# Four of the 26 embedding tables moved from the one-hot matmul path to indirect row gathers on GpSimd with VectorE pooling, and the index split re-sequenced with semaphores

A Trainium2 kernel in raw Bass, reviewed for correctness before it was run.

## The reference

~~~python
import numpy as np
import jax
import jax.numpy as jnp
def _softmax(x, axis=-1):
    return jax.nn.softmax(x, axis=axis)
def _gelu(x):
    return jax.nn.gelu(x, approximate=True)
def _silu(x):
    return jax.nn.silu(x)
def _sigmoid(x):
    return jax.nn.sigmoid(x)
def _layernorm(x, axis=-1, eps=1e-05):
    m = jnp.mean(x, axis=axis, keepdims=True)
    v = jnp.var(x, axis=axis, keepdims=True)
    return (x - m) / jnp.sqrt(v + eps)
def _scatter_add(tgt, idx, src, axis=0):
    return tgt.at[idx].add(src)
def _segment_sum(src, seg, n):
    return jax.ops.segment_sum(src, seg, n)
kernel_name = 'mk_rec_standalone_d1_rec_r8_f362c4'
def setup_inputs(seed: int=0):
    np.random.seed(seed)
    _w = jnp.asarray
    def _rec_inputs():
        import jax
        import jax.numpy as jnp
        _rk = jax.random.key(seed)
        r_dense_features = -0.000520686 + 1.00062 * jax.random.normal(jax.random.fold_in(_rk, 1), (512, 512), jnp.float32)
        r_sparse_features = jax.random.randint(jax.random.fold_in(_rk, 2), (26, 512, 50), 0, 12500, jnp.int32)
        return (r_dense_features, r_sparse_features)
    r_dense_features, r_sparse_features = _rec_inputs()
    def _L0_rec_setup():
        import jax, jax.numpy as jnp
        import numpy as np
        NUM_TABLES = 26
        NUM_EMB = 12500
        EMB_DIM = 64
        DENSE_DIM = 512
        BATCH = 512
        BAG = 50
        HIDDEN_OUT = 512
        def _mlp(x, w1, b1, w2, b2):
            h = jax.nn.relu(x @ w1.T + b1)
            return jax.nn.relu(h @ w2.T + b2)
        key = jax.random.key(seed)
        ks = jax.random.split(key, 12)
        dense_features = jax.random.normal(ks[0], (BATCH, DENSE_DIM), dtype=jnp.float32)
        sparse_features = jax.random.randint(ks[1], (NUM_TABLES, BATCH, BAG), 0, NUM_EMB, dtype=jnp.int64)
        emb_tables = jax.random.normal(ks[2], (NUM_TABLES, NUM_EMB, EMB_DIM), dtype=jnp.float32) * 0.01
        d_w1 = jax.random.normal(ks[3], (DENSE_DIM, DENSE_DIM), dtype=jnp.float32) * (1.0 / np.sqrt(DENSE_DIM))
        d_b1 = jnp.zeros((DENSE_DIM,), dtype=jnp.float32)
        d_w2 = jax.random.normal(ks[4], (EMB_DIM, DENSE_DIM), dtype=jnp.float32) * (1.0 / np.sqrt(DENSE_DIM))
        d_b2 = jnp.zeros((EMB_DIM,), dtype=jnp.float32)
        feat_dim = EMB_DIM * NUM_TABLES + EMB_DIM
        o_w1 = jax.random.normal(ks[5], (HIDDEN_OUT, feat_dim), dtype=jnp.float32) * (1.0 / np.sqrt(feat_dim))
        o_b1 = jnp.zeros((HIDDEN_OUT,), dtype=jnp.float32)
        o_w2 = jax.random.normal(ks[6], (1, HIDDEN_OUT), dtype=jnp.float32) * (1.0 / np.sqrt(HIDDEN_OUT))
        o_b2 = jnp.zeros((1,), dtype=jnp.float32)
        return dict(dense_features=dense_features, sparse_features=sparse_features, emb_tables=emb_tables, d_w1=d_w1, d_b1=d_b1, d_w2=d_w2, d_b2=d_b2, o_w1=o_w1, o_b1=o_b1, o_w2=o_w2, o_b2=o_b2)
    _L0_rec_all = _L0_rec_setup()
    _L0_rec_in = {k: v for k, v in _L0_rec_all.items() if k in ('emb_tables', 'd_w1', 'd_b1', 'd_w2', 'd_b2', 'o_w1', 'o_b1', 'o_w2', 'o_b2')}
    del _L0_rec_all
    return {'r_dense_features': r_dense_features, 'r_sparse_features': r_sparse_features, 'L0_rec_emb_tables': _L0_rec_in['emb_tables'], 'L0_rec_d_w1': _L0_rec_in['d_w1'], 'L0_rec_d_b1': _L0_rec_in['d_b1'], 'L0_rec_d_w2': _L0_rec_in['d_w2'], 'L0_rec_d_b2': _L0_rec_in['d_b2'], 'L0_rec_o_w1': _L0_rec_in['o_w1'], 'L0_rec_o_b1': _L0_rec_in['o_b1'], 'L0_rec_o_w2': _L0_rec_in['o_w2'], 'L0_rec_o_b2': _L0_rec_in['o_b2']}
def reference(r_dense_features, r_sparse_features, L0_rec_emb_tables, L0_rec_d_w1, L0_rec_d_b1, L0_rec_d_w2, L0_rec_d_b2, L0_rec_o_w1, L0_rec_o_b1, L0_rec_o_w2, L0_rec_o_b2):
    import jax
    import jax.numpy as jnp
    def _L0_rec_ref(dense_features, sparse_features, emb_tables, d_w1, d_b1, d_w2, d_b2, o_w1, o_b1, o_w2, o_b2):
        import jax, jax.numpy as jnp
        import numpy as np
        NUM_TABLES = 26
        NUM_EMB = 12500
        EMB_DIM = 64
        DENSE_DIM = 512
        BATCH = 512
        BAG = 50
        HIDDEN_OUT = 512
        def _mlp(x, w1, b1, w2, b2):
            h = jax.nn.relu(x @ w1.T + b1)
            return jax.nn.relu(h @ w2.T + b2)
        dense_x = _mlp(dense_features, d_w1, d_b1, d_w2, d_b2)
        pooled = jax.vmap(lambda tbl, idx: jnp.take(tbl, idx, axis=0).sum(axis=1))(emb_tables, sparse_features)
        B = dense_features.shape[0]
        emb_x = jnp.transpose(pooled, (1, 0, 2)).reshape(B, -1)
        features = jnp.concatenate([dense_x, emb_x], axis=1)
        logits = _mlp(features, o_w1, o_b1, o_w2, o_b2)
        return logits
    y = _L0_rec_ref(r_dense_features, r_sparse_features, L0_rec_emb_tables, L0_rec_d_w1, L0_rec_d_b1, L0_rec_d_w2, L0_rec_d_b2, L0_rec_o_w1, L0_rec_o_b1, L0_rec_o_w2, L0_rec_o_b2)
    return y
_drawn_inputs = setup_inputs
def setup_inputs(seed=0):
    import zlib
    import numpy as np
    out = dict(_drawn_inputs(seed))
    spreads = {'L0_rec_d_b1': (0.0, 0.1), 'L0_rec_d_b2': (0.0, 0.1), 'L0_rec_o_b1': (0.0, 0.1)}
    factors = {}
    for name, (base, spread) in spreads.items():
        noise = np.random.default_rng([zlib.crc32(name.encode()), seed]).standard_normal(out[name].shape)
        drawn = base * np.exp(spread * noise) if base else spread * noise
        out[name] = jnp.asarray(drawn.astype(out[name].dtype))
    for name, factor in factors.items():
        out[name] = (out[name] * factor).astype(out[name].dtype)
    return out
~~~

## The kernel before

This version passed the check below.

~~~python
from contextlib import ExitStack
import concourse.bass as bass
from concourse import mybir
def embedding_bag_mlp_program(nc, dense_T, bag_index, tables, d_w1T, d_b1, d_w2T, d_b2,
                              o_w1T, o_b1, o_w2T, o_b2, logits):
    fp32, bf16 = mybir.dt.float32, mybir.dt.bfloat16
    ALU = mybir.AluOpType
    ACT = mybir.ActivationFunctionType
    AX = mybir.AxisListType
    P = 128
    T, V, E = tables.shape
    DD, B = dense_T.shape
    HID = o_w1T.shape[1]
    BAG = 50
    ROWS = -(-V // P)
    LAST = V - (P - 1) * ROWS
    HALF = P // 2
    SLOT = P
    NSLOT = B // SLOT
    PAIRS = SLOT // 2
    GROUP = 512 // ROWS
    CHUNK = 2 * GROUP
    GROUPS = [(q, min(GROUP, PAIRS - q)) for q in range(0, PAIRS, GROUP)]
    CHUNKS = [(q, min(CHUNK, PAIRS - q)) for q in range(0, PAIRS, CHUNK)]
    NC, NG = len(CHUNKS), len(GROUPS)
    AHEAD = 2
    PIECES = 7
    PW = ROWS // PIECES * E
    PIECE_AT = {(1, 1): 0, (1, 4): 1, (2, 0): 2, (2, 3): 3, (2, 5): 4, (3, 1): 5, (3, 4): 6}
    MAGIC = 1.5 * 2.0 ** 23
    KD, KH, KF = DD // P, HID // P, T * E // P
    assert ROWS % PIECES == 0 and T % 2 == 0 and NSLOT % 2 == 0 and NSLOT * NC % 2 == 0
    assert NSLOT * NG % 2 == 0 and BAG <= HALF
    ctx = ExitStack()
    with ctx:
        def sb(name, shape, dt):
            return ctx.enter_context(nc.sbuf_tensor(name, shape, dt))
        def pb(name, shape, dt=fp32):
            return ctx.enter_context(nc.psum_tensor(name, shape, dt))
        def sem(name):
            return ctx.enter_context(nc.semaphore(name))
        tab = [sb(f"table{i}", [P, ROWS * E], fp32) for i in range(2)]
        res = [sb(f"residual{i}", [P, ROWS * E], fp32) for i in range(2)]
        counts = [sb(f"counts{i}", [P, SLOT * ROWS], bf16) for i in range(2)]
        oh_hi = [sb(f"onehot_hi{i}", [P, CHUNK, P], bf16) for i in range(2)]
        oh_lo = [sb(f"onehot_lo{i}", [P, CHUNK, ROWS], bf16) for i in range(2)]
        pooled = sb("pooled", [P, NSLOT * T * E], fp32)
        idx = [sb(f"bag_index{i}", [P, B // 2], fp32) for i in range(2)]
        hi2 = [sb(f"hi_twice{i}", [P, B // 2, 2], bf16) for i in range(2)]
        lo2 = [sb(f"lo_twice{i}", [P, B // 2, 2], bf16) for i in range(2)]
        quot, hi_f = (sb(n, [P, B // 2], fp32) for n in ("quotient", "hi_float"))
        inv_rows = sb("inverse_rows", [P, 1], fp32)
        ramp = sb("ramp", [P, P], bf16)
        ident = sb("ident", [P, P], fp32)
        part_sum = [sb(f"part_sum{i}", [P, E], fp32) for i in range(2)]
        dense_x = sb("dense_x", [E, B], fp32)
        b_d1 = sb("bias_d1", [P, KH], fp32)
        b_d2 = sb("bias_d2", [E, 1], fp32)
        b_o1 = sb("bias_o1", [P, KH], fp32)
        b_o2 = sb("bias_o2", [1, 1], fp32)
        w_o2 = sb("weight_o2", [P, KH], fp32)
        out_row = hi_f[0:1, :], quot[0:1, :]
        parts = [x[:, :].bitcast(bf16) for x in tab]
        parts_h = [x.rearrange("p (w h) -> p w h", h=2) for x in parts]
        res_h = [x[:, :].bitcast(bf16).rearrange("p (w h) -> p w h", h=2) for x in res]
        pooled_s = pooled[:, :].rearrange("p (s f) -> p s f", s=NSLOT)
        xT = res[1][:, 0:KD * B].rearrange("p (k n) -> p k n", k=KD)
        w_d1 = res[1][:, KD * B:KD * (B + HID)].rearrange("p (k n) -> p k n", k=KD)
        w_d2 = res[1][:, KD * (B + HID):KD * (B + HID) + KH * E].rearrange("p (k n) -> p k n", k=KH)
        h_d = pooled[:, 0:KH * B].rearrange("p (k n) -> p k n", k=KH)
        KW = (ROWS * E) // HID
        w_a = tab[0][:, 0:KW * HID].rearrange("p (k n) -> p k n", k=KW)
        w_b = res[0][:, 0:(KF - KW) * HID].rearrange("p (k n) -> p k n", k=KF - KW)
        w_dense = res[0][0:E, (KF - KW) * HID:(KF - KW + 1) * HID]
        h_o = res[1][:, 0:KH * B].rearrange("p (k n) -> p k n", k=KH)
        KC = (KF + 1) // 2
        feat = [counts[k // KC][:, :].bitcast(fp32)[:, (k % KC) * B:(k % KC + 1) * B] for k in range(KF)]
        w_feat = [w_a[:, k, :] if k < KW else w_b[:, k - KW, :] for k in range(KF)]
        ps_cnt = [pb(f"ps_counts{i}", [P, 2, 512]) for i in range(2)]
        ps_acc = [pb(f"ps_pooled{i}", [P, 512]) for i in range(2)]
        ps_mlp = [pb(f"ps_mlp{i}", [P, 512]) for i in range(2)]
        constants = sem("constants")
        tails_zero = sem("tails_zero")
        table_loaded = [sem(f"table_loaded{i}") for i in range(2)]
        index_loaded = [sem(f"index_loaded{i}") for i in range(2)]
        index_split = sem("index_split")
        onehot_ready = sem("onehot_ready")
        group_ready = sem("group_ready")
        counts_ready = sem("counts_ready")
        residual_ready = sem("residual_ready")
        parts_ready = sem("parts_ready")
        slot_done = sem("slot_done")
        reduced = sem("reduced")
        acc_free = sem("acc_free")
        dense_loaded = sem("dense_loaded")
        weights_loaded = sem("weights_loaded")
        mlp_ready = sem("mlp_ready")
        mlp_used = sem("mlp_used")
        feat_ready = sem("feat_ready")
        feat_used = [sem(f"feat_used{i}") for i in range(2)]
        out_stored = sem("out_stored")
        GT, CT = NSLOT * NG, NSLOT * NC
        LOADS = 3 * 16
        LOOPS = T // 2 - 1
        def groups_before(s, c):
            return s * NG + min(2 * c, NG)
        block = ctx.enter_context(nc.Block())
        @block.sync
        def _(sp):
            def load_table(t, i):
                for p0, p1 in ((0, 112), (112, P - 1)):
                    sp.dma_start(tab[i][p0:p1, :],
                                 tables[t, p0 * ROWS:p1 * ROWS, :].rearrange("(p r) e -> p (r e)", r=ROWS)
                                 ).then_inc(table_loaded[i], 16)
                sp.dma_start(tab[i][P - 1:P, 0:LAST * E],
                             tables[t, (P - 1) * ROWS:V, :].rearrange("(p r) e -> p (r e)", p=1)
                             ).then_inc(table_loaded[i], 16)
            sp.wait_ge(tails_zero, 2)
            load_table(0, 0)
            with nc.allow_non_contiguous_dma(reason="bias columns, once"):
                for dst, src in ((xT, dense_T.rearrange("(k p) n -> p k n", p=P)),
                                 (w_d1, d_w1T.rearrange("(k p) n -> p k n", p=P)),
                                 (w_d2, d_w2T.rearrange("(k p) n -> p k n", p=P)),
                                 (b_d1[:, :], d_b1.rearrange("(k p) -> p k", p=P)),
                                 (b_d2[:, :], d_b2.rearrange("(p n) -> p n", n=1)),
                                 (b_o1[:, :], o_b1.rearrange("(k p) -> p k", p=P)),
                                 (b_o2[:, :], o_b2.rearrange("(p n) -> p n", n=1)),
                                 (w_o2[:, :], o_w2T.rearrange("(k p) n -> p (k n)", p=P))):
                    sp.dma_start(dst, src).then_inc(dense_loaded, 16)
            load_table(1, 1)
            with sp.Fori(0, LOOPS) as u:
                sp.wait_ge(slot_done, u * (2 * NSLOT) + NSLOT)
                load_table(u * 2 + 2, 0)
                sp.wait_ge(slot_done, u * (2 * NSLOT) + 2 * NSLOT)
                load_table(u * 2 + 3, 1)
            sp.wait_ge(slot_done, (T - 1) * NSLOT)
            for dst, src in ((w_a, o_w1T[E:E + KW * P, :].rearrange("(k p) n -> p k n", p=P)),
                             (w_b, o_w1T[E + KW * P:, :].rearrange("(k p) n -> p k n", p=P)),
                             (w_dense, o_w1T[0:E, :])):
                sp.dma_start(dst, src).then_inc(weights_loaded, 16)
            sp.wait_ge(mlp_used, 2 * KH + 3)
            for h in range(2):
                sp.dma_start(logits[h * (B // 2):(h + 1) * (B // 2), :].rearrange("b n -> n b"), out_row[h]
                             ).then_inc(out_stored, 16)
            sp.wait_ge(out_stored, 32)
        @block.gpsimd
        def _(pool):
            nc.gpsimd.iota(ramp[:, :], pattern=[[1, P]], base=0, channel_multiplier=0,
                           allow_small_or_imprecise_dtypes=True).then_inc(constants, 1)
            nc.gpsimd.memset(ident[:, :], 0.0).then_inc(constants, 1)
            pool.wait_ge(constants, 2)
            nc.gpsimd.affine_select(out=ident[:, :], in_=ident[:, :], compare_op=ALU.not_equal, fill=1.0,
                                    base=0, pattern=[[-1, P]], channel_multiplier=1).then_inc(constants, 1)
            nc.gpsimd.memset(inv_rows[:, :], 1.0 / ROWS)
            pool.drain()
            def load_index(t, i):
                pool.dma_start(idx[i][:, :], bag_index[t, :, :]).then_inc(index_loaded[i], 16)
            def split_index(t, i, turn, load):
                two = [P, B // 2, 2]
                pool.wait_ge(index_loaded[i], turn * 16 + 16)
                nc.gpsimd.tensor_tensor(quot[:, :], idx[i][:, :], inv_rows[:, :].broadcast_to([P, B // 2]), ALU.mult)
                pool.drain()
                nc.gpsimd.tensor_scalar(hi_f[:, :], quot[:, :], -(ROWS - 1) / (2.0 * ROWS), None, ALU.add)
                pool.drain()
                nc.gpsimd.tensor_scalar(quot[:, :], hi_f[:, :], MAGIC, None, ALU.add)
                pool.drain()
                nc.gpsimd.tensor_scalar(hi_f[:, :], quot[:, :], -MAGIC, None, ALU.add)
                pool.drain()
                nc.gpsimd.tensor_scalar(quot[:, :], hi_f[:, :], -float(ROWS), None, ALU.mult)
                pool.drain()
                if not (isinstance(t, int) and t < 2):
                    pool.wait_ge(onehot_ready, t * CT - CT)
                nc.gpsimd.tensor_tensor(lo2[i][:, :, :], idx[i][:, :].unsqueeze(2).broadcast_to(two),
                                        quot[:, :].unsqueeze(2).broadcast_to(two), ALU.add
                                        ).then_inc(index_split, 1)
                nc.gpsimd.tensor_copy(hi2[i][:, :, :], hi_f[:, :].unsqueeze(2).broadcast_to(two)
                                      ).then_inc(index_split, 1)
                pool.drain()
                if load:
                    load_index(t + 2, i)
            load_index(0, 0)
            load_index(1, 1)
            split_index(0, 0, 0, True)
            split_index(1, 1, 0, True)
            with pool.Fori(1, LOOPS) as u:
                split_index(u * 2, 0, u, True)
                split_index(u * 2 + 1, 1, u, True)
            split_index(T - 2, 0, LOOPS, False)
            split_index(T - 1, 1, LOOPS, False)
        @block.vector
        def _(dve):
            def onehots(t, i, n):
                k, c = divmod(n, NC)
                q0, m = CHUNKS[c]
                if n == 0:
                    dve.wait_ge(index_split, t * 2 + 2)
                if n >= 2 or not isinstance(t, int) or t >= 1:
                    dve.wait_ge(group_ready, t * GT + groups_before(*divmod(n - 1, NC)))
                col = k * PAIRS + q0
                for dst, src, w in ((oh_hi[n % 2], hi2[i], P), (oh_lo[n % 2], lo2[i], ROWS)):
                    shape = [P, m, w // 2, 2]
                    last = nc.vector.tensor_tensor(
                        dst[:, 0:m, :].rearrange("p m (w two) -> p m w two", two=2),
                        src[:, col:col + m, :].unsqueeze(2).broadcast_to(shape),
                        ramp[:, 0:w].rearrange("p (w two) -> p w two", two=2).unsqueeze(1).broadcast_to(shape),
                        ALU.is_equal)
                last.then_inc(onehot_ready, 1)
            def residual(t, i, x, turn):
                if x == 0:
                    dve.wait_ge(table_loaded[i], turn * LOADS + LOADS)
                w = slice(x * PW, (x + 1) * PW)
                nc.vector.tensor_tensor(res[i][:, w], tab[i][:, w], parts_h[i][:, w, 1], ALU.subtract
                                        ).then_inc(residual_ready, 1)
            def last_part(t, i, x):
                w = slice(x * PW, (x + 1) * PW)
                dve.wait_ge(residual_ready, t * PIECES + x + 1)
                nc.vector.tensor_tensor(parts_h[i][:, w, 0], res[i][:, w], res_h[i][:, w, 1], ALU.subtract
                                        ).then_inc(parts_ready, 1)
            def pool_slot(t, k):
                s = t * NSLOT + k
                acc = ps_acc[k % 2]
                dve.wait_ge(slot_done, s + 1)
                nc.vector.tensor_reduce(part_sum[k % 2][:, :], acc[:, 0:2 * E].rearrange("p (e h) -> p e h", h=2),
                                        AX.X, ALU.add).then_inc(reduced, 1)
                dve.wait_ge(reduced, s + 1)
                nc.vector.tensor_tensor(pooled_s[:, k, bass.ds(t * E, E)], part_sum[k % 2][:, :], acc[:, 2 * E:3 * E],
                                        ALU.add).then_inc(acc_free, 1)
            def table(t, i, turn_next, last):
                for k in range(NSLOT):
                    for p in range(NC):
                        n = (k + 1) * NC + AHEAD + p
                        x = None if last else PIECE_AT.get((k, p))
                        if x is not None:
                            residual(t + 1, 1 - i, x, turn_next)
                        if n < CT:
                            onehots(t, i, n)
                        elif not last:
                            onehots(t + 1, 1 - i, n - CT)
                        if x is not None:
                            last_part(t + 1, 1 - i, x)
                    pool_slot(t, k)
            nc.vector.memset(part_sum[0][:, :], 0.0).then_inc(acc_free, 2)
            for i in range(2):
                nc.vector.memset(tab[i][96:P, LAST * E:], 0.0).then_inc(tails_zero, 1)
            dve.wait_ge(constants, 1)
            for n in range(NC + AHEAD):
                onehots(0, 0, n)
                if n >= AHEAD:
                    residual(0, 0, n - AHEAD, 0)
                    last_part(0, 0, n - AHEAD)
            dve.wait_ge(mlp_used, KH + 1)
            with dve.Fori(0, LOOPS) as u:
                table(u * 2, 0, u, False)
                table(u * 2 + 1, 1, u + 1, False)
            table(T - 2, 0, LOOPS, False)
            table(T - 1, 1, None, True)
            for k in range(1, KF, 2):
                dve.wait_ge(feat_ready, k + 1)
                nc.vector.tensor_copy(feat[k], ps_mlp[1][:, :]).then_inc(feat_used[1], 1)
        @block.scalar
        def _(act):
            def copy_counts(t, n):
                k, g = divmod(n, NG)
                q0, m = GROUPS[g]
                out = counts[k % 2][:, :].rearrange("p (h x) -> p h x", h=2)
                act.wait_ge(group_ready, t * GT + n + 1)
                nc.scalar.activation(out[:, :, q0 * ROWS:(q0 + m) * ROWS], ps_cnt[n % 2][:, :, 0:m * ROWS],
                                     ACT.Copy).then_inc(counts_ready, 1)
            def relu(dst, ps, bias, n):
                act.wait_ge(mlp_ready, n)
                nc.scalar.activation(dst, ps, ACT.Relu, bias=bias).then_inc(mlp_used, 1)
            def table(t, last):
                for n in range(NG, GT):
                    copy_counts(t, n)
                if not last:
                    for n in range(NG):
                        copy_counts(t + 1, n)
            for n in range(NG):
                copy_counts(0, n)
            act.wait_ge(dense_loaded, 8 * 16)
            for m in range(KH):
                relu(h_d[:, m, :], ps_mlp[m % 2][:, :], b_d1[:, m:m + 1], m + 1)
            relu(dense_x[:, :], ps_mlp[KH % 2][0:E, :], b_d2[:, :], KH + 1)
            with act.Fori(0, LOOPS) as u:
                table(u * 2, False)
                table(u * 2 + 1, False)
            table(T - 2, False)
            table(T - 1, True)
            for k in range(0, KF, 2):
                act.wait_ge(feat_ready, k + 1)
                nc.scalar.activation(feat[k], ps_mlp[0][:, :], ACT.Copy).then_inc(feat_used[0], 1)
            for m in range(KH):
                relu(h_o[:, m, :], ps_mlp[m % 2][:, :], b_o1[:, m:m + 1], KH + 1 + m + 1)
            for h in range(2):
                relu(out_row[h], ps_mlp[KH % 2][0:1, h * (B // 2):(h + 1) * (B // 2)], b_o2[:, :], 2 * KH + 2)
        @block.tensor
        def _(pe):
            def count_group(t, n):
                k, g = divmod(n, NG)
                q0, m = GROUPS[g]
                c = g // 2
                ch = k * NC + c
                pe.wait_ge(onehot_ready, t * CT + ch + 1)
                if n >= 2 or not isinstance(t, int) or t >= 1:
                    pe.wait_ge(counts_ready, t * GT + n - 1)
                for q in range(m):
                    for h in range(2):
                        j = slice(h * HALF, h * HALF + BAG)
                        x = q0 + q - CHUNKS[c][0]
                        last = nc.tensor.matmul(ps_cnt[n % 2][:, h, q * ROWS:(q + 1) * ROWS],
                                                oh_hi[ch % 2][j, x, :], oh_lo[ch % 2][j, x, :],
                                                start=True, stop=True)
                last.then_inc(group_ready, 1)
            def accumulate(t, i, k, l0, l1):
                acc = ps_acc[k % 2]
                cnt = counts[k % 2][:, :].rearrange("p (b l) -> p b l", l=ROWS)
                if l0 == 0:
                    if k == 0:
                        pe.wait_ge(parts_ready, t * PIECES + PIECES)
                    pe.wait_ge(counts_ready, t * GT + (k + 1) * NG)
                    pe.wait_ge(acc_free, t * NSLOT + k + 1)
                for l in range(l0, l1):
                    e = slice(l * E, (l + 1) * E)
                    nc.tensor.matmul(acc[:, 0:2 * E], cnt[:, :, l], parts[i][:, 2 * l * E:2 * (l + 1) * E],
                                     start=(l == 0), stop=(l == ROWS - 1), skip_group_check=True)
                    last = nc.tensor.matmul(acc[:, 2 * E:3 * E], cnt[:, :, l], res_h[i][:, e, 1],
                                            start=False, stop=(l == ROWS - 1), skip_group_check=True)
                if l1 == ROWS:
                    last.then_inc(slot_done, 1)
            def table(t, i, last):
                for k in range(NSLOT):
                    for g in range(NG):
                        n = (k + 1) * NG + g
                        if n < GT:
                            count_group(t, n)
                        elif not last:
                            count_group(t + 1, n - GT)
                        accumulate(t, i, k, g * ROWS // NG, (g + 1) * ROWS // NG)
            def layer(ps, lhs, rhs, n):
                if n >= 3:
                    pe.wait_ge(mlp_used, n - 2)
                for k, (a, b) in enumerate(zip(lhs, rhs)):
                    last = nc.tensor.matmul(ps, a, b, start=(k == 0), stop=(k == len(lhs) - 1))
                last.then_inc(mlp_ready, 1)
            for n in range(NG):
                count_group(0, n)
            pe.wait_ge(dense_loaded, 8 * 16)
            for m in range(KH):
                layer(ps_mlp[m % 2][:, :], [w_d1[:, k, m * P:(m + 1) * P] for k in range(KD)],
                      [xT[:, k, :] for k in range(KD)], m + 1)
            pe.wait_ge(mlp_used, KH)
            layer(ps_mlp[KH % 2][0:E, :], [w_d2[:, k, :] for k in range(KH)],
                  [h_d[:, k, :] for k in range(KH)], KH + 1)
            with pe.Fori(0, LOOPS) as u:
                table(u * 2, 0, False)
                table(u * 2 + 1, 1, False)
            table(T - 2, 0, False)
            table(T - 1, 1, True)
            pe.wait_ge(acc_free, T * NSLOT + 2)
            pe.wait_ge(constants, 3)
            pe.wait_ge(mlp_used, KH + 1)
            for k in range(KF):
                if k >= 2:
                    pe.wait_ge(feat_used[k % 2], k // 2)
                for s in range(NSLOT):
                    last = nc.tensor.transpose(ps_mlp[k % 2][:, s * P:(s + 1) * P],
                                               pooled_s[:, s, k * P:(k + 1) * P], ident[:, :])
                last.then_inc(feat_ready, 1)
            pe.wait_ge(weights_loaded, 3 * 16)
            pe.wait_ge(feat_used[0], (KF + 1) // 2)
            pe.wait_ge(feat_used[1], KF // 2)
            for m in range(KH):
                c = slice(m * P, (m + 1) * P)
                layer(ps_mlp[m % 2][:, :], [w_dense[:, c]] + [w[:, c] for w in w_feat],
                      [dense_x[:, :]] + feat, KH + 1 + m + 1)
            pe.wait_ge(mlp_used, 2 * KH + 1)
            layer(ps_mlp[KH % 2][0:1, :], [w_o2[:, k:k + 1] for k in range(KH)],
                  [h_o[:, k, :] for k in range(KH)], 2 * KH + 2)
def kernel(r_dense_features, r_sparse_features, L0_rec_emb_tables, L0_rec_d_w1, L0_rec_d_b1, L0_rec_d_w2,
           L0_rec_d_b2, L0_rec_o_w1, L0_rec_o_b1, L0_rec_o_w2, L0_rec_o_b2):
    import concourse.bacc as bacc
    import numpy as np
    from concourse.bass_utils import run_bass_kernel_spmd
    a = np.asarray
    sparse = a(r_sparse_features)
    tables, batch, bag = sparse.shape
    by_pair = sparse.reshape(tables, batch // 128, 2, 64, bag).transpose(0, 2, 4, 1, 3)
    by_pair = np.pad(by_pair, ((0, 0), (0, 0), (0, 64 - bag), (0, 0), (0, 0)))
    arrays = {
        "dense_T": a(r_dense_features).T,
        "bag_index": by_pair.reshape(tables, 128, batch // 2),
        "tables": a(L0_rec_emb_tables),
        "d_w1T": a(L0_rec_d_w1).T,
        "d_b1": a(L0_rec_d_b1),
        "d_w2T": a(L0_rec_d_w2).T,
        "d_b2": a(L0_rec_d_b2),
        "o_w1T": a(L0_rec_o_w1).T,
        "o_b1": a(L0_rec_o_b1),
        "o_w2T": a(L0_rec_o_w2).T,
        "o_b2": a(L0_rec_o_b2),
    }
    arrays = {n: np.ascontiguousarray(x) for n, x in arrays.items()}
    nc = bacc.Bacc("TRN2", target_bir_lowering=False, num_devices=1)
    args = [nc.dram_tensor(n, x.shape, mybir.dt.from_np(x.dtype), kind="ExternalInput").ap()
            for n, x in arrays.items()]
    out = nc.dram_tensor("logits", (batch, 1), mybir.dt.float32, kind="ExternalOutput").ap()
    embedding_bag_mlp_program(nc, *args, out)
    r = run_bass_kernel_spmd(nc, [arrays], core_ids=[0])
    return r.results[0]["logits"]
~~~

## The change

The last four tables no longer go through the one-hot count and matmul path. GpSimd gathers their rows directly from DRAM with indirect DMAs, in ten steps of five bag entries per table. VectorE reduces each batch and adds it to `pooled` while TensorE works on the other 22 tables. The index split replaces its drains with semaphore waits, so GpSimd can interleave splitting, index loads and gathers. Two gather buffers and four row-index buffers keep transfers in flight.

~~~diff
--- before.py
+++ after.py
@@ -1,15 +1,17 @@
 from contextlib import ExitStack
 import concourse.bass as bass
 from concourse import mybir
-def embedding_bag_mlp_program(nc, dense_T, bag_index, tables, d_w1T, d_b1, d_w2T, d_b2,
+def embedding_bag_mlp_program(nc, dense_T, bag_index, gather_index, tables, d_w1T, d_b1, d_w2T, d_b2,
                               o_w1T, o_b1, o_w2T, o_b2, logits):
-    fp32, bf16 = mybir.dt.float32, mybir.dt.bfloat16
+    fp32, bf16, i32 = mybir.dt.float32, mybir.dt.bfloat16, mybir.dt.int32
     ALU = mybir.AluOpType
     ACT = mybir.ActivationFunctionType
     AX = mybir.AxisListType
     P = 128
-    T, V, E = tables.shape
+    ALL, V, E = tables.shape
+    STEPS, G, _, GN = gather_index.shape
+    T = ALL - G
     DD, B = dense_T.shape
     HID = o_w1T.shape[1]
     BAG = 50
     ROWS = -(-V // P)
@@ -26,12 +28,15 @@
     AHEAD = 2
     PIECES = 7
     PW = ROWS // PIECES * E
     PIECE_AT = {(1, 1): 0, (1, 4): 1, (2, 0): 2, (2, 3): 3, (2, 5): 4, (3, 1): 5, (3, 4): 6}
+    SUM_AT = {(1, 0): 0, (3, 0): 1}
     MAGIC = 1.5 * 2.0 ** 23
-    KD, KH, KF = DD // P, HID // P, T * E // P
+    KD, KH, KF = DD // P, HID // P, ALL * E // P
+    GJ = GN // NSLOT
     assert ROWS % PIECES == 0 and T % 2 == 0 and NSLOT % 2 == 0 and NSLOT * NC % 2 == 0
     assert NSLOT * NG % 2 == 0 and BAG <= HALF
+    assert G == 4 and STEPS * GJ == BAG and STEPS == T // 2 - 1
     ctx = ExitStack()
     with ctx:
         def sb(name, shape, dt):
             return ctx.enter_context(nc.sbuf_tensor(name, shape, dt))
@@ -43,14 +48,19 @@
         res = [sb(f"residual{i}", [P, ROWS * E], fp32) for i in range(2)]
         counts = [sb(f"counts{i}", [P, SLOT * ROWS], bf16) for i in range(2)]
         oh_hi = [sb(f"onehot_hi{i}", [P, CHUNK, P], bf16) for i in range(2)]
         oh_lo = [sb(f"onehot_lo{i}", [P, CHUNK, ROWS], bf16) for i in range(2)]
-        pooled = sb("pooled", [P, NSLOT * T * E], fp32)
+        pooled = sb("pooled", [P, NSLOT * ALL * E], fp32)
         idx = [sb(f"bag_index{i}", [P, B // 2], fp32) for i in range(2)]
         hi2 = [sb(f"hi_twice{i}", [P, B // 2, 2], bf16) for i in range(2)]
         lo2 = [sb(f"lo_twice{i}", [P, B // 2, 2], bf16) for i in range(2)]
         quot, hi_f = (sb(n, [P, B // 2], fp32) for n in ("quotient", "hi_float"))
-        inv_rows = sb("inverse_rows", [P, 1], fp32)
+        step_const = sb("step_constants", [P, 5], fp32)
+        g_raw = [sb(f"gather_index{i}", [P, GN], i32) for i in range(2)]
+        g_row = [sb(f"gather_row{i}", [P, GN], i32) for i in range(G)]
+        g_base = sb("gather_base", [P, G, GN], i32)
+        g_buf = [sb(f"gathered_rows{i}", [P, NSLOT, GJ, E], fp32) for i in range(2)]
+        g_sum = [sb(f"gathered_sum{i}", [P, NSLOT, E], fp32) for i in range(2)]
         ramp = sb("ramp", [P, P], bf16)
         ident = sb("ident", [P, P], fp32)
         part_sum = [sb(f"part_sum{i}", [P, E], fp32) for i in range(2)]
         dense_x = sb("dense_x", [E, B], fp32)
@@ -66,9 +76,9 @@
         pooled_s = pooled[:, :].rearrange("p (s f) -> p s f", s=NSLOT)
         xT = res[1][:, 0:KD * B].rearrange("p (k n) -> p k n", k=KD)
         w_d1 = res[1][:, KD * B:KD * (B + HID)].rearrange("p (k n) -> p k n", k=KD)
         w_d2 = res[1][:, KD * (B + HID):KD * (B + HID) + KH * E].rearrange("p (k n) -> p k n", k=KH)
-        h_d = pooled[:, 0:KH * B].rearrange("p (k n) -> p k n", k=KH)
+        h_d = pooled_s[:, 0:KH, 0:B]
         KW = (ROWS * E) // HID
         w_a = tab[0][:, 0:KW * HID].rearrange("p (k n) -> p k n", k=KW)
         w_b = res[0][:, 0:(KF - KW) * HID].rearrange("p (k n) -> p k n", k=KF - KW)
         w_dense = res[0][0:E, (KF - KW) * HID:(KF - KW + 1) * HID]
@@ -82,8 +92,9 @@
         constants = sem("constants")
         tails_zero = sem("tails_zero")
         table_loaded = [sem(f"table_loaded{i}") for i in range(2)]
         index_loaded = [sem(f"index_loaded{i}") for i in range(2)]
+        index_steps = sem("index_steps")
         index_split = sem("index_split")
         onehot_ready = sem("onehot_ready")
         group_ready = sem("group_ready")
         counts_ready = sem("counts_ready")
@@ -91,8 +102,13 @@
         parts_ready = sem("parts_ready")
         slot_done = sem("slot_done")
         reduced = sem("reduced")
         acc_free = sem("acc_free")
+        g_loaded = [sem(f"gather_index_loaded{i}") for i in range(2)]
+        gathered = [sem(f"gathered{i}") for i in range(2)]
+        rows_ready = sem("rows_ready")
+        g_free = sem("gather_buffer_free")
+        g_zero = sem("gather_zero")
         dense_loaded = sem("dense_loaded")
         weights_loaded = sem("weights_loaded")
         mlp_ready = sem("mlp_ready")
         mlp_used = sem("mlp_used")
@@ -150,44 +166,85 @@
             nc.gpsimd.memset(ident[:, :], 0.0).then_inc(constants, 1)
             pool.wait_ge(constants, 2)
             nc.gpsimd.affine_select(out=ident[:, :], in_=ident[:, :], compare_op=ALU.not_equal, fill=1.0,
                                     base=0, pattern=[[-1, P]], channel_multiplier=1).then_inc(constants, 1)
-            nc.gpsimd.memset(inv_rows[:, :], 1.0 / ROWS)
+            for c, v in enumerate((-(ROWS - 1) / 2.0, 1.0 / ROWS, MAGIC, -MAGIC, -float(ROWS))):
+                nc.gpsimd.memset(step_const[:, c:c + 1], v)
+            nc.gpsimd.iota(g_base[:, :, :], pattern=[[V, G], [0, GN]], base=T * V, channel_multiplier=0)
             pool.drain()
             def load_index(t, i):
                 pool.dma_start(idx[i][:, :], bag_index[t, :, :]).then_inc(index_loaded[i], 16)
-            def split_index(t, i, turn, load):
-                two = [P, B // 2, 2]
+            def split_index(t, i, turn):
+                one, two = [P, B // 2], [P, B // 2, 2]
                 pool.wait_ge(index_loaded[i], turn * 16 + 16)
-                nc.gpsimd.tensor_tensor(quot[:, :], idx[i][:, :], inv_rows[:, :].broadcast_to([P, B // 2]), ALU.mult)
-                pool.drain()
-                nc.gpsimd.tensor_scalar(hi_f[:, :], quot[:, :], -(ROWS - 1) / (2.0 * ROWS), None, ALU.add)
-                pool.drain()
-                nc.gpsimd.tensor_scalar(quot[:, :], hi_f[:, :], MAGIC, None, ALU.add)
-                pool.drain()
-                nc.gpsimd.tensor_scalar(hi_f[:, :], quot[:, :], -MAGIC, None, ALU.add)
-                pool.drain()
-                nc.gpsimd.tensor_scalar(quot[:, :], hi_f[:, :], -float(ROWS), None, ALU.mult)
-                pool.drain()
+                if not (isinstance(t, int) and t < 1):
+                    pool.wait_ge(index_split, t * 2)
+                src, n = idx[i], t * 5
+                for c, (dst, op) in enumerate(((quot, ALU.add), (hi_f, ALU.mult), (quot, ALU.add),
+                                               (hi_f, ALU.add), (quot, ALU.mult))):
+                    if c > 0:
+                        pool.wait_ge(index_steps, n + c)
+                    nc.gpsimd.tensor_tensor(dst[:, :], src[:, :], step_const[:, c:c + 1].broadcast_to(one), op
+                                            ).then_inc(index_steps, 1)
+                    src = dst
                 if not (isinstance(t, int) and t < 2):
                     pool.wait_ge(onehot_ready, t * CT - CT)
+                pool.wait_ge(index_steps, n + 5)
                 nc.gpsimd.tensor_tensor(lo2[i][:, :, :], idx[i][:, :].unsqueeze(2).broadcast_to(two),
                                         quot[:, :].unsqueeze(2).broadcast_to(two), ALU.add
                                         ).then_inc(index_split, 1)
                 nc.gpsimd.tensor_copy(hi2[i][:, :, :], hi_f[:, :].unsqueeze(2).broadcast_to(two)
                                       ).then_inc(index_split, 1)
-                pool.drain()
-                if load:
-                    load_index(t + 2, i)
+            def load_gather_index(step, g):
+                pool.dma_start(g_raw[g % 2][:, :], gather_index[step, g, :, :]).then_inc(g_loaded[g % 2], 16)
+            def rows(step, g, tables_split):
+                step, g = (step, g) if g < G else (step + 1, g - G)
+                n = step * G + g
+                if tables_split is not None:
+                    pool.wait_ge(index_split, tables_split * 2)
+                if not (isinstance(step, int) and n == 0):
+                    pool.wait_ge(rows_ready, n)
+                    pool.wait_ge(g_free, n)
+                pool.wait_ge(g_loaded[g % 2], step * (8 * G) + (g // 2 + 1) * 16)
+                nc.gpsimd.tensor_tensor(g_row[g][:, :], g_raw[g % 2][:, :], g_base[:, g, :], ALU.add
+                                        ).then_inc(rows_ready, 1)
+            def gather(step, g):
+                h = g % 2
+                for x in range(GN):
+                    s_, j = divmod(x, GJ)
+                    nc.gpsimd.indirect_dma_start(g_buf[h][:, s_, j, :], None, tables.rearrange("t v e -> (t v) e"),
+                                                 bass.IndirectOffsetOnAxis(g_row[g][:, x:x + 1], 0)
+                                                 ).then_inc(gathered[h], 16)
+            def batch(step, g, tables_split=None, index=None, left=G):
+                if g + 1 < left:
+                    rows(step, g + 1, tables_split)
+                else:
+                    pool.wait_ge(rows_ready, STEPS * G)
+                    pool.wait_ge(g_free, STEPS * G)
+                if g + 2 < left:
+                    load_gather_index(*((step, g + 2) if g + 2 < G else (step + 1, g + 2 - G)))
+                if index is not None:
+                    load_index(*index)
+                gather(step, g)
             load_index(0, 0)
             load_index(1, 1)
-            split_index(0, 0, 0, True)
-            split_index(1, 1, 0, True)
-            with pool.Fori(1, LOOPS) as u:
-                split_index(u * 2, 0, u, True)
-                split_index(u * 2 + 1, 1, u, True)
-            split_index(T - 2, 0, LOOPS, False)
-            split_index(T - 1, 1, LOOPS, False)
+            load_gather_index(0, 0)
+            load_gather_index(0, 1)
+            split_index(0, 0, 0)
+            split_index(1, 1, 0)
+            rows(0, 0, 2)
+            batch(0, 0, 2, (2, 0), 2 * G)
+            def beside(u, last):
+                left = G if last else 2 * G
+                for i in range(2):
+                    t = u * 2 + i
+                    batch(u, 2 * i + 1, t + 2, None if last and i else (t + 3, 1 - i), left)
+                    if 2 * i + 2 < left:
+                        batch(*((u, 2) if i == 0 else (u + 1, 0)), left=left if i == 0 else G)
+                    split_index(t + 2, i, u + 1)
+            with pool.Fori(0, STEPS - 1) as u:
+                beside(u, False)
+            beside(STEPS - 1, True)
         @block.vector
         def _(dve):
             def onehots(t, i, n):
                 k, c = divmod(n, NC)
@@ -224,11 +281,22 @@
                                         AX.X, ALU.add).then_inc(reduced, 1)
                 dve.wait_ge(reduced, s + 1)
                 nc.vector.tensor_tensor(pooled_s[:, k, bass.ds(t * E, E)], part_sum[k % 2][:, :], acc[:, 2 * E:3 * E],
                                         ALU.add).then_inc(acc_free, 1)
-            def table(t, i, turn_next, last):
+            def sum_gathered(step, g):
+                h = g % 2
+                n = step * G + g
+                f = slice((T + g) * E, (T + g + 1) * E)
+                dve.wait_ge(gathered[h], step * (8 * G * GN) + (g // 2 + 1) * (16 * GN))
+                nc.vector.tensor_reduce(g_sum[h][:, :, :], g_buf[h][:, :, :, :].rearrange("p s j e -> p s e j"),
+                                        AX.X, ALU.add).then_inc(g_free, 1)
+                dve.wait_ge(g_free, n + 3)
+                nc.vector.tensor_tensor(pooled_s[:, :, f], pooled_s[:, :, f], g_sum[h][:, :, :], ALU.add)
+            def table(t, i, turn_next, last, step):
                 for k in range(NSLOT):
                     for p in range(NC):
+                        if step is not None and (k, p) in SUM_AT:
+                            sum_gathered(step, 2 * i + SUM_AT[k, p])
                         n = (k + 1) * NC + AHEAD + p
                         x = None if last else PIECE_AT.get((k, p))
                         if x is not None:
                             residual(t + 1, 1 - i, x, turn_next)
@@ -241,20 +309,23 @@
                     pool_slot(t, k)
             nc.vector.memset(part_sum[0][:, :], 0.0).then_inc(acc_free, 2)
             for i in range(2):
                 nc.vector.memset(tab[i][96:P, LAST * E:], 0.0).then_inc(tails_zero, 1)
+            nc.vector.memset(pooled_s[:, :, T * E:], 0.0).then_inc(g_zero, 1)
+            nc.vector.memset(part_sum[1][:, :], 0.0).then_inc(g_free, 2)
+            dve.wait_ge(g_zero, 1)
             dve.wait_ge(constants, 1)
             for n in range(NC + AHEAD):
                 onehots(0, 0, n)
                 if n >= AHEAD:
                     residual(0, 0, n - AHEAD, 0)
                     last_part(0, 0, n - AHEAD)
             dve.wait_ge(mlp_used, KH + 1)
             with dve.Fori(0, LOOPS) as u:
-                table(u * 2, 0, u, False)
-                table(u * 2 + 1, 1, u + 1, False)
-            table(T - 2, 0, LOOPS, False)
-            table(T - 1, 1, None, True)
+                table(u * 2, 0, u, False, u)
+                table(u * 2 + 1, 1, u + 1, False, u)
+            table(T - 2, 0, LOOPS, False, None)
+            table(T - 1, 1, None, True, None)
             for k in range(1, KF, 2):
                 dve.wait_ge(feat_ready, k + 1)
                 nc.vector.tensor_copy(feat[k], ps_mlp[1][:, :]).then_inc(feat_used[1], 1)
         @block.scalar
@@ -385,11 +456,15 @@
     sparse = a(r_sparse_features)
     tables, batch, bag = sparse.shape
     by_pair = sparse.reshape(tables, batch // 128, 2, 64, bag).transpose(0, 2, 4, 1, 3)
     by_pair = np.pad(by_pair, ((0, 0), (0, 0), (0, 64 - bag), (0, 0), (0, 0)))
+    gathered, steps = 4, 10
+    by_step = sparse[tables - gathered:].reshape(gathered, batch // 128, 128, steps, bag // steps)
+    by_step = by_step.transpose(3, 0, 2, 1, 4).reshape(steps, gathered, 128, -1)
     arrays = {
         "dense_T": a(r_dense_features).T,
         "bag_index": by_pair.reshape(tables, 128, batch // 2),
+        "gather_index": by_step,
         "tables": a(L0_rec_emb_tables),
         "d_w1T": a(L0_rec_d_w1).T,
         "d_b1": a(L0_rec_d_b1),
         "d_w2T": a(L0_rec_d_w2).T,
~~~

## The check

The check is the build for the chip, then a run in the instruction-level simulator with its race detector on. The run must end, and the outputs must be finite and agree with the reference within bounds. The ways it can end:

A. it passes
B. a data race: two accesses to the same memory (SBUF, PSUM or DRAM) that nothing orders, a PSUM bank conflict among them
C. a semaphore race: a wait that different increments can meet, or an increment or clear that is not ordered with a wait and can change what the wait sees
D. deadlock or hang: instructions wait on each other for ever, whether the build finds the cycle, the simulator stops, or the run times out
E. NaN or inf turns up in an output or on the way
F. wrong values: finite, but they differ from the reference by more than the check allows
G. a read of memory that was never written or still holds another tile's data, or an access out of bounds
H. the build refuses the kernel: no space, an operand or instruction that the hardware rules do not allow, or a check of the builder such as low-precision accumulation
I. the chip stops the program with an error

## The review, before the run

Sizes: `ALL`=26, `G`=4, `T`=22, `STEPS`=10, `GN`=20, `GJ`=5, `ROWS`=98, `NC`=7, `NG`=13, `CT`=28. The asserts hold. Batch n = `step * G + g` runs 0..39.

**Gather buffers, the place of least trust.** `g_free` starts at 2 and reaches n+3 after the reduce of batch n.
- `batch` issues `rows(n+1)` before `gather(n)`. That call waits `g_free` ≥ n+1, so the reduce of n-2 has finished with `g_buf[h]`.
- The last batch waits 40, which is the reduce of 37. Safe.
- No two batches of one parity overlap, so `gathered[h]` is not ambiguous. It gains 20·16=320 per batch and 640 per step, matching `step * (8 * G * GN)`.

**Row indices.** `gather(n)` follows the `rows_ready` ≥ n+1 wait, or ≥ 40 at the end, so `g_row` is complete. `g_row[g]` is rewritten by `rows(n+4)`, which waits `g_free` ≥ n+4; sum n+1 is then done, and so is gather n. Safe.

**Raw indices.** `load_gather_index` for n+2 follows `rows_ready` ≥ n+1, so `rows(n)` has finished reading that half. Per parity, `g_loaded` gains 32 per step, matching `8 * G`. Safe.

**Trip counts.** The prologue issues gather (0,0). `beside(u)` issues (u,1), (u,2), (u,3), (u+1,0) for u=0..8, and the tail issues (9,1..3). That is 40 gathers against 40 sums in tables 0..19. Splits cover 0..21. Index loads end at 20 in the loop and 21 in the tail.

**Bag indices.** Each later `load_index(t + 3, 1 - i)` follows `index_split` ≥ (t+2)·2, so split t+1 no longer reads that buffer. The prologue load of table 2 follows `index_split` ≥ 4.

**Split scratch.** The first write of `quot` waits `index_split` ≥ 2t. Each later step waits its predecessor through `index_steps`, and `lo2` waits n+5. `lo2`/`hi2` still wait `t * CT - CT`.

**Deadlock.** VectorE first needs split t+1 at `(2, 5)` of table t. Split 2u is preceded by rows 4u-1, which needs sum 4u-4 at `(1, 0)` of table 2u-2. Split 2u+1, split 21 apart, is preceded by rows 4u+1, which needs sum 4u-2 at `(1, 0)` of table 2u-1; split 21 is preceded by the wait for 40, which needs sum 37 at `(3, 0)` of table 18. These sums precede the VectorE waits that need those splits, and each sum's gather is already issued. No cycle.

**Accumulator.** `pooled_s[:, :, T * E:]` is zeroed and `g_zero` is awaited. `h_d` is now `pooled_s[:, 0:KH, 0:B]`, columns 0..511 of each slot, clear of 1408..1663. The pooled add carries no increment, but the next sum waits on a later VectorE reduce. TensorE waits `acc_free` ≥ 90 from a later VectorE instruction. The passing version already relies on this FIFO completion for `oh_hi`. `g_sum[h]` is reused two sums later, after such a wait.

**Layout.** `by_step` is (step, table, partition, slot·5+j), matching `divmod(x, GJ)`. Partition p of slot s is batch row 128s+p, the same as h·64+q in the count path.

**Indices and dtypes.** `g_base` is 275000+12500g. The largest row is 324999, exact in int32 and below 2^24. The gather source is the whole flattened table, so no bounds problem arises.

**Numerics.** (idx-48.5)/98 stays within 0.495 of the high part, so the MAGIC rounding is right. Gathered sums are fp32.

**Space.** SBUF needs about 211,100 bytes per partition with small padding. The Trainium skill's SBUF page gives about 208 KiB usable (212,992). It fits with under 2 KiB spare, the main build risk. The indirect DMA form, the zero-step iota and semaphore values up to 6400 are smaller unknowns.

A 80%, B 5%, C 3%, D 3%, E 1%, F 2%, G 1%, H 4%, I 1%.

Forecast: A

## The result

The version passed the check.

## An earlier try

An earlier version of this change gave wrong values:

~~~text
output 0 (512, 1): relative error 1.011e+00 (under 2e-2 is asked for); farthest at (114, 0): 0.68245929479599 for 0.0846913605928421
~~~

From that version to this one:

~~~diff
--- before.py
+++ after.py
@@ -54,9 +54,9 @@
         hi2 = [sb(f"hi_twice{i}", [P, B // 2, 2], bf16) for i in range(2)]
         lo2 = [sb(f"lo_twice{i}", [P, B // 2, 2], bf16) for i in range(2)]
         quot, hi_f = (sb(n, [P, B // 2], fp32) for n in ("quotient", "hi_float"))
-        minus_mid = sb("minus_mid_row", [P, 1], fp32)
+        step_const = sb("step_constants", [P, 5], fp32)
         g_raw = [sb(f"gather_index{i}", [P, GN], i32) for i in range(2)]
-        g_row = [sb(f"gather_row{i}", [P, GN], i32) for i in range(2)]
+        g_row = [sb(f"gather_row{i}", [P, GN], i32) for i in range(G)]
         g_base = sb("gather_base", [P, G, GN], i32)
         g_buf = [sb(f"gathered_rows{i}", [P, NSLOT, GJ, E], fp32) for i in range(2)]
         g_sum = [sb(f"gathered_sum{i}", [P, NSLOT, E], fp32) for i in range(2)]
@@ -77,7 +77,7 @@
         xT = res[1][:, 0:KD * B].rearrange("p (k n) -> p k n", k=KD)
         w_d1 = res[1][:, KD * B:KD * (B + HID)].rearrange("p (k n) -> p k n", k=KD)
         w_d2 = res[1][:, KD * (B + HID):KD * (B + HID) + KH * E].rearrange("p (k n) -> p k n", k=KH)
-        h_d = pooled[:, 0:KH * B].rearrange("p (k n) -> p k n", k=KH)
+        h_d = pooled_s[:, 0:KH, 0:B]
         KW = (ROWS * E) // HID
         w_a = tab[0][:, 0:KW * HID].rearrange("p (k n) -> p k n", k=KW)
         w_b = res[0][:, 0:(KF - KW) * HID].rearrange("p (k n) -> p k n", k=KF - KW)
@@ -93,6 +93,7 @@
         tails_zero = sem("tails_zero")
         table_loaded = [sem(f"table_loaded{i}") for i in range(2)]
         index_loaded = [sem(f"index_loaded{i}") for i in range(2)]
+        index_steps = sem("index_steps")
         index_split = sem("index_split")
         onehot_ready = sem("onehot_ready")
         group_ready = sem("group_ready")
@@ -104,7 +105,8 @@
         acc_free = sem("acc_free")
         g_loaded = [sem(f"gather_index_loaded{i}") for i in range(2)]
         gathered = [sem(f"gathered{i}") for i in range(2)]
-        g_summed = sem("gather_summed")
+        rows_ready = sem("rows_ready")
+        g_free = sem("gather_buffer_free")
         g_zero = sem("gather_zero")
         dense_loaded = sem("dense_loaded")
         weights_loaded = sem("weights_loaded")
@@ -165,64 +167,80 @@
             pool.wait_ge(constants, 2)
             nc.gpsimd.affine_select(out=ident[:, :], in_=ident[:, :], compare_op=ALU.not_equal, fill=1.0,
                                     base=0, pattern=[[-1, P]], channel_multiplier=1).then_inc(constants, 1)
-            nc.gpsimd.memset(minus_mid[:, :], -(ROWS - 1) / 2.0)
+            for c, v in enumerate((-(ROWS - 1) / 2.0, 1.0 / ROWS, MAGIC, -MAGIC, -float(ROWS))):
+                nc.gpsimd.memset(step_const[:, c:c + 1], v)
             nc.gpsimd.iota(g_base[:, :, :], pattern=[[V, G], [0, GN]], base=T * V, channel_multiplier=0)
             pool.drain()
             def load_index(t, i):
                 pool.dma_start(idx[i][:, :], bag_index[t, :, :]).then_inc(index_loaded[i], 16)
-            def split_index(t, i, turn, load):
-                two = [P, B // 2, 2]
+            def split_index(t, i, turn):
+                one, two = [P, B // 2], [P, B // 2, 2]
                 pool.wait_ge(index_loaded[i], turn * 16 + 16)
-                nc.gpsimd.tensor_tensor(quot[:, :], idx[i][:, :], minus_mid[:, :].broadcast_to([P, B // 2]), ALU.add)
-                pool.drain()
-                nc.gpsimd.tensor_scalar(hi_f[:, :], quot[:, :], 1.0 / ROWS, MAGIC, ALU.mult, ALU.add)
-                pool.drain()
-                nc.gpsimd.tensor_scalar(quot[:, :], hi_f[:, :], -MAGIC, 1.0, ALU.add, ALU.mult)
-                pool.drain()
-                nc.gpsimd.tensor_scalar(hi_f[:, :], quot[:, :], -float(ROWS), 0.0, ALU.mult, ALU.add)
-                pool.drain()
+                if not (isinstance(t, int) and t < 1):
+                    pool.wait_ge(index_split, t * 2)
+                src, n = idx[i], t * 5
+                for c, (dst, op) in enumerate(((quot, ALU.add), (hi_f, ALU.mult), (quot, ALU.add),
+                                               (hi_f, ALU.add), (quot, ALU.mult))):
+                    if c > 0:
+                        pool.wait_ge(index_steps, n + c)
+                    nc.gpsimd.tensor_tensor(dst[:, :], src[:, :], step_const[:, c:c + 1].broadcast_to(one), op
+                                            ).then_inc(index_steps, 1)
+                    src = dst
                 if not (isinstance(t, int) and t < 2):
                     pool.wait_ge(onehot_ready, t * CT - CT)
+                pool.wait_ge(index_steps, n + 5)
                 nc.gpsimd.tensor_tensor(lo2[i][:, :, :], idx[i][:, :].unsqueeze(2).broadcast_to(two),
-                                        hi_f[:, :].unsqueeze(2).broadcast_to(two), ALU.add
+                                        quot[:, :].unsqueeze(2).broadcast_to(two), ALU.add
                                         ).then_inc(index_split, 1)
-                nc.gpsimd.tensor_copy(hi2[i][:, :, :], quot[:, :].unsqueeze(2).broadcast_to(two)
+                nc.gpsimd.tensor_copy(hi2[i][:, :, :], hi_f[:, :].unsqueeze(2).broadcast_to(two)
                                       ).then_inc(index_split, 1)
-                pool.drain()
-                if load:
-                    load_index(t + 2, i)
             def load_gather_index(step, g):
                 pool.dma_start(g_raw[g % 2][:, :], gather_index[step, g, :, :]).then_inc(g_loaded[g % 2], 16)
-            def gather(step, g, load):
+            def rows(step, g, tables_split):
+                step, g = (step, g) if g < G else (step + 1, g - G)
+                n = step * G + g
+                if tables_split is not None:
+                    pool.wait_ge(index_split, tables_split * 2)
+                if not (isinstance(step, int) and n == 0):
+                    pool.wait_ge(rows_ready, n)
+                    pool.wait_ge(g_free, n)
+                pool.wait_ge(g_loaded[g % 2], step * (8 * G) + (g // 2 + 1) * 16)
+                nc.gpsimd.tensor_tensor(g_row[g][:, :], g_raw[g % 2][:, :], g_base[:, g, :], ALU.add
+                                        ).then_inc(rows_ready, 1)
+            def gather(step, g):
                 h = g % 2
-                n = step * G + g
-                pool.wait_ge(g_loaded[h], step * (8 * G) + (g // 2 + 1) * 16)
-                if g >= 2 or not isinstance(step, int) or step >= 1:
-                    pool.wait_ge(g_summed, n - 1)
-                nc.gpsimd.tensor_tensor(g_row[h][:, :], g_raw[h][:, :], g_base[:, g, :], ALU.add)
-                pool.drain()
-                if load:
-                    load_gather_index(*((step, g + 2) if g < 2 else (step + 1, g - 2)))
                 for x in range(GN):
                     s_, j = divmod(x, GJ)
                     nc.gpsimd.indirect_dma_start(g_buf[h][:, s_, j, :], None, tables.rearrange("t v e -> (t v) e"),
-                                                 bass.IndirectOffsetOnAxis(g_row[h][:, x:x + 1], 0)
+                                                 bass.IndirectOffsetOnAxis(g_row[g][:, x:x + 1], 0)
                                                  ).then_inc(gathered[h], 16)
+            def batch(step, g, tables_split=None, index=None, left=G):
+                if g + 1 < left:
+                    rows(step, g + 1, tables_split)
+                else:
+                    pool.wait_ge(rows_ready, STEPS * G)
+                    pool.wait_ge(g_free, STEPS * G)
+                if g + 2 < left:
+                    load_gather_index(*((step, g + 2) if g + 2 < G else (step + 1, g + 2 - G)))
+                if index is not None:
+                    load_index(*index)
+                gather(step, g)
             load_index(0, 0)
             load_index(1, 1)
             load_gather_index(0, 0)
             load_gather_index(0, 1)
-            split_index(0, 0, 0, True)
-            split_index(1, 1, 0, True)
-            gather(0, 0, True)
+            split_index(0, 0, 0)
+            split_index(1, 1, 0)
+            rows(0, 0, 2)
+            batch(0, 0, 2, (2, 0), 2 * G)
             def beside(u, last):
+                left = G if last else 2 * G
                 for i in range(2):
-                    gather(u, 2 * i + 1, not (last and i == 1))
-                    if i == 0:
-                        gather(u, 2, not last)
-                    elif not last:
-                        gather(u + 1, 0, True)
-                    split_index(u * 2 + i + 2, i, u + 1, not last)
+                    t = u * 2 + i
+                    batch(u, 2 * i + 1, t + 2, None if last and i else (t + 3, 1 - i), left)
+                    if 2 * i + 2 < left:
+                        batch(*((u, 2) if i == 0 else (u + 1, 0)), left=left if i == 0 else G)
+                    split_index(t + 2, i, u + 1)
             with pool.Fori(0, STEPS - 1) as u:
                 beside(u, False)
             beside(STEPS - 1, True)
@@ -270,8 +288,8 @@
                 f = slice((T + g) * E, (T + g + 1) * E)
                 dve.wait_ge(gathered[h], step * (8 * G * GN) + (g // 2 + 1) * (16 * GN))
                 nc.vector.tensor_reduce(g_sum[h][:, :, :], g_buf[h][:, :, :, :].rearrange("p s j e -> p s e j"),
-                                        AX.X, ALU.add).then_inc(g_summed, 1)
-                dve.wait_ge(g_summed, n + 1)
+                                        AX.X, ALU.add).then_inc(g_free, 1)
+                dve.wait_ge(g_free, n + 3)
                 nc.vector.tensor_tensor(pooled_s[:, :, f], pooled_s[:, :, f], g_sum[h][:, :, :], ALU.add)
             def table(t, i, turn_next, last, step):
                 for k in range(NSLOT):
@@ -293,6 +311,7 @@
             for i in range(2):
                 nc.vector.memset(tab[i][96:P, LAST * E:], 0.0).then_inc(tails_zero, 1)
             nc.vector.memset(pooled_s[:, :, T * E:], 0.0).then_inc(g_zero, 1)
+            nc.vector.memset(part_sum[1][:, :], 0.0).then_inc(g_free, 2)
             dve.wait_ge(g_zero, 1)
             dve.wait_ge(constants, 1)
             for n in range(NC + AHEAD):
~~~

## Why

**The accumulator.** The earlier try decides this place best. VectorE adds every gathered sum into `pooled_s[:, :, f]`, with `f = slice((T + g) * E, (T + g + 1) * E)`. Those columns, 1408..1663 of each slot, must therefore be zero before the first add. They are cleared by `nc.vector.memset(pooled_s[:, :, T * E:], 0.0)`, and `dve.wait_ge(g_zero, 1)` follows.

The dense hidden layer borrows `pooled` as scratch after that. In the earlier try it was `pooled[:, 0:KH * B]`, a run of 4·512 = 2048 columns. A slot is `ALL * E` = 1664 columns wide, so the run covered all of slot 0, including 1408..1663.

The order was fixed, not racy. TensorE's first `count_group` waits for `onehot_ready`, which VectorE raises only after the zeroing. The dense layers come later on TensorE, ScalarE's Relu writes `h_d` after them, and VectorE enters its loop only after `dve.wait_ge(mlp_used, KH + 1)`. The sums were therefore added onto Relu outputs, which gives wrong values with no race.

The run also into slot 1, columns 0..383, does no harm, because `pool_slot` writes those columns outright. Only batch rows 0..127 should be wrong, and the reported worst row, 114, is one of them. The present `h_d = pooled_s[:, 0:KH, 0:B]` uses columns 0..511 of each slot. All of these are overwritten by `pool_slot`, and none is accumulated into.

**Gather buffers.** `g_free` starts at 2 and is n+3 after the reduce of batch n. Before `gather(n)`, `rows(n+1)` waits `pool.wait_ge(g_free, n)` with its own n, which is n+1; the last batch waits for 40 itself. The reduces of 0..n-2 are then done and `g_buf[h]` is free. One less in that wait could let rows land in a buffer still being reduced.

**Row indices.** `rows(n+4)` reuses `g_row[g]` after `g_free` ≥ n+4, so the reduce of n+1 is done. VectorE runs in order, so batch n was awaited on `gathered` earlier.

**Gather counts.** Each parity gains 20·16 = 320 per batch and 640 per step, as `step * (8 * G * GN)` says. The prologue, nine loop trips and the tail issue 1 + 36 + 3 = 40 batches, and VectorE makes 40 sums.

**Index split.** Each of the five steps after the first waits for its predecessor through `index_steps`. The first waits `index_split` ≥ 2t, so the last readers of `quot` and `hi_f` are done. Without that wait, nothing would order the write of `quot` in splits 1 and 21 against the read for `lo2` in the split before; ahead of splits 2 to 20 a `rows` call already waits for the same count.

**No deadlock.** VectorE needs split t+1 only at `(2, 5)` of table t. The sums that GpSimd awaits before that split stand earlier in VectorE's code, the last of them at `(1, 0)`, or for split 21 at `(3, 0)` of table 18.

**What is not settled.** The diff from the earlier try also changes the split, the drains and the row buffers. No run has only `h_d` changed, so the cause is read from the code and from row 114, not isolated. Only the worst element is printed, so whether rows 128..511 were right is not shown.

## On a chip

The pass leaves open whether the pooled add, which carries no increment, is covered by later VectorE completions on silicon. The Trainium skill's PSUM page calls that queue strict FIFO, while its VectorE page measured stale same-engine reads between consecutive instructions with no semaphore. Whether 20 back-to-back indirect DMAs stay within the descriptor carveout, and what the change does to speed, rests on nothing shown.

## The review in hindsight

The forecast was right. The deciding step is the accumulator line: "`h_d` is now `pooled_s[:, 0:KH, 0:B]`, columns 0..511 of each slot, clear of 1408..1663." The earlier try's wrong values are best explained by that overlap, and the review closed it with column numbers.

The line does not say why the overlap would have mattered. Columns 0..511 are scratch too, but they are later written outright, while 1408..1663 are added to.

The review named the gather buffers as the place of least trust. The fault read from the earlier try sat in the scratch alias instead. The semaphore counts given for the gather buffers hold.

## What to carry to other kernels

When a buffer turns from written outright into accumulated into, list every alias that writes it between the zeroing and the last read of the total. Work out what each flat slice of that buffer covers in slots: here a slot was 1664 columns wide before and after the change, and 2048 flat columns cover all of slot 0 and 384 columns of slot 1. Such an overlap can be fully ordered, so a race detector has nothing to report and a run shows it in the values alone; the batch row of the worst error can name the slot.
